# A change to a kernel

A Trainium2 kernel in Tile. Each change is traced through the code before it is run; then its result is given, and at the end why.

## The inputs

From the reference program:

~~~python
kernel_name = 'mk_adj_preln_d2_adj_64_eb52b3'
_drawn_inputs = setup_inputs
def setup_inputs(seed: int = 0):
    np.random.seed(seed)
    _w = jnp.asarray
    def _rec_inputs():
        import jax
        import jax.numpy as jnp
        _gk = jax.random.key(seed)
        x = -0.006082 + 1.001 * jax.random.normal(jax.random.fold_in(_gk, 1), (128, 128, 64), jnp.float32)
        _a = jax.random.bernoulli(jax.random.fold_in(_gk, 2), 0.0625, (128, 128, 128))
        _a = jnp.logical_or(_a, jnp.swapaxes(_a, -1, -2))
        _a = jnp.logical_or(_a, jnp.eye(128, dtype=bool))
        _af = _a.astype(jnp.float32)
        _af = _af * jax.random.uniform(jax.random.fold_in(_gk, 3), (128, 128, 128), jnp.float32, 0.05, 4.42607)
        adj = _af
        return x, adj
    x, adj = _rec_inputs()
    def _L0_gnn_setup():
        import jax, jax.numpy as jnp
        import numpy as np
        key = jax.random.key(seed)
        ks = jax.random.split(key, 6)
        B, N, F, H, O = (2, 512, 64, 192, 64)
        x = jax.random.normal(ks[0], (B, N, F), dtype=jnp.float32)
        adj = jax.random.normal(ks[1], (B, N, N), dtype=jnp.float32)
        W1 = jax.random.normal(ks[2], (2 * F, H), dtype=jnp.float32) * (1.0 / np.sqrt(2 * F))
        b1 = jax.random.normal(ks[3], (H,), dtype=jnp.float32) * 0.02
        W2 = jax.random.normal(ks[4], (H, O), dtype=jnp.float32) * (1.0 / np.sqrt(H))
        b2 = jax.random.normal(ks[5], (O,), dtype=jnp.float32) * 0.02
        return {'x': x, 'adj': adj, 'W1': W1, 'b1': b1, 'W2': W2, 'b2': b2}
    _L0_gnn_all = _L0_gnn_setup()
    _L0_gnn_in = {k: v for k, v in _L0_gnn_all.items() if k in ('W1', 'b1', 'W2', 'b2', )}
    del _L0_gnn_all
    def _L1_gnn_setup():
        import jax, jax.numpy as jnp
        import numpy as np
        B, N, F_IN, F_OUT = (32, 2048, 64, 64)
        key = jax.random.key(seed)
        k1, k2, k3 = jax.random.split(key, 3)
        vertices = jax.random.normal(k1, (B, N, F_IN), dtype=jnp.float32)
        g_mat = jax.random.uniform(k2, (B, N, N), dtype=jnp.float32)
        W = jax.random.normal(k3, (F_OUT, F_IN), dtype=jnp.float32) * (1.0 / np.sqrt(F_IN))
        return {'vertices': vertices, 'g_mat': g_mat, 'W': W}
    _L1_gnn_all = _L1_gnn_setup()
    _L1_gnn_in = {k: v for k, v in _L1_gnn_all.items() if k in ('W', )}
    del _L1_gnn_all
    return {
        "x": x,
        "adj": adj,
        "L0_gnn_W1": _L0_gnn_in["W1"],
        "L0_gnn_b1": _L0_gnn_in["b1"],
        "L0_gnn_W2": _L0_gnn_in["W2"],
        "L0_gnn_b2": _L0_gnn_in["b2"],
        "L1_gnn_W": _L1_gnn_in["W"],
    }
def setup_inputs(seed=0):
    import zlib
    import numpy as np
    out = dict(_drawn_inputs(seed))
    spreads = {}
    factors = {}
    for name, (base, spread) in spreads.items():
        noise = np.random.default_rng([zlib.crc32(name.encode()), seed]).standard_normal(out[name].shape)
        drawn = base * np.exp(spread * noise) if base else spread * noise
        out[name] = jnp.asarray(drawn.astype(out[name].dtype))
    for name, factor in factors.items():
        out[name] = (out[name] * factor).astype(out[name].dtype)
    return out
~~~

## The kernel

This version passes the check below. Parts that the changes do not touch are left out, as marked.

~~~python
from contextlib import ExitStack
import concourse.bass as bass
import concourse.tile as tile
from concourse import mybir
from concourse.masks import make_identity, make_upper_triangular
from concourse._compat import with_exitstack
F32 = mybir.dt.float32
F16 = mybir.dt.float16
BF16 = mybir.dt.bfloat16
I32 = mybir.dt.int32
AF = mybir.ActivationFunctionType
ALU = mybir.AluOpType
AX = mybir.AxisListType
PSUM = bass.MemoryType.PSUM
DRAM = bass.MemoryType.DRAM
P = 128
F = 64
H = 192
O = 64
EPS = 1e-5
G = 8
HG = 4
SIZES = (8, 24, 96)
ACT3 = (2,)
CAP = 8
RB = 47
BLK = ((0, 47), (47, 47), (94, 34))
SEGS = ((2, 106), (2, 72), (2, 38), (2, 20), (4, 8), (4, 2))
NT = 512
NEG = -32768.0
AT = dict(
    S2=(0.0, 1.0),
    S1B=(0.0, 1.0),
    S1A=(0.0, 1.0),
    permt=(0.25, 0.75),
    S4a=(0.3, 0.45, 0.7),
    S4b=(0.15, 0.45, 0.75),
    S4c=(0.5, 0.55, 0.65, 0.8, 0.9, 0.95),
    S0A1=(0.0, 0.4),
    S0B1=(0.4, 0.8),
    S1A1=(0.7, 0.8, 0.85, 0.9),
# ... lines 42 to 50 left out
def tile_kernel(ctx: ExitStack, tc: tile.TileContext, x, adj, W1, b1, W2, b2, W, out):
    nc = tc.nc
    B = x.shape[0]
    NGR = B // G
    NH = 2 * NGR
    sizes, left = [], B
# ... lines 57 to 61 left out
    first = [sum(sizes[:n]) // G for n in range(len(sizes))]
    batch_of = [n for n, z in enumerate(sizes) for _ in range(z // G)]
    const = ctx.enter_context(tc.tile_pool(name="const", bufs=1))
    dr = ctx.enter_context(tc.tile_pool(name="dr", bufs=2, space=DRAM))
    pctx = ctx.enter_context(ExitStack())
    pz = pctx.enter_context(tc.tile_pool(name="pz", bufs=3, space=PSUM))
    px = pctx.enter_context(tc.tile_pool(name="px", bufs=2, space=PSUM))
    def ct(shape, dt, name):
        return const.tile(shape, dt, tag=name, name=name)
    s0 = ctx.enter_context(tc.tile_pool(name="s0", bufs=2))
    prep = ctx.enter_context(tc.tile_pool(name="prep", bufs=1))
    work = ctx.enter_context(ExitStack())
    sp = work.enter_context(tc.tile_pool(name="sp", bufs=2))
    groups = [dict() for _ in range(NGR)]
    batches = [dict() for _ in sizes]
    def pt_(shape, dt, name, tag=None):
        return prep.tile(shape, dt, tag=tag or name, name=name)
    turn = [0, True]
    def misc(shape, dt, name):
        turn[0] += 1
        if turn[1] and turn[0] % 2:
            z = pz.tile([P, 2, 512], F32, tag="z", name=name)[:, 0, :]
            if dt != F32:
                z = z.bitcast(dt)
            n = 1
            for k in shape[1:]:
                n *= k
            z = z[0 : shape[0], 0:n]
            if len(shape) == 3:
                z = z.rearrange("p (a b) -> p a b", a=shape[1])
            elif len(shape) == 4:
                z = z.rearrange("p (a b c) -> p a b c", a=shape[1], b=shape[2])
            return z
        return px.tile(shape, dt, tag="px", name=name)
    ident = ct([P, P], F32, "ident")
# ... lines 97 to 101 left out
    nc.vector.memset(tri[0:64, 64:128], 0.0)
    nc.vector.scalar_tensor_tensor(tri, ident, POS0, tri, ALU.mult, ALU.add)
    half = ct([P, 2], F16, "half")
    nc.vector.memset(half, 0.0)
    nc.vector.memset(half[0:64, 0:1], 1.0)
    nc.vector.memset(half[64:128, 1:2], 1.0)
    iop = ct([P, 1], F32, "iop")
    nc.gpsimd.iota(iop, [[0, 1]], base=0, channel_multiplier=1, allow_small_or_imprecise_dtypes=True)
    ec = ct([P, 32], F16, "ec")
    nc.gpsimd.iota(ec, [[1, 32]], base=int(OV0 + POS0) + CAP + 1, channel_multiplier=0, allow_small_or_imprecise_dtypes=True)
    row16 = ct([P, P], F16, "row16")
    nc.gpsimd.iota(row16, [[1, P]], base=0, channel_multiplier=0, allow_small_or_imprecise_dtypes=True)
    big16 = ct([P, P], F16, "big16")
    nc.vector.tensor_scalar(big16, ident, 2048.0, None, ALU.mult)
    bd = ct([P, 3, G, G], F16, "bd")
    nc.gpsimd.memset(bd, 0.0)
    eps = ct([P, 1], F32, "eps")
    nc.gpsimd.memset(eps, EPS)
    seg_at, seg_e = [], []
    at = e = 0
    for c, w in SEGS:
        seg_at.append(at)
        seg_e.append(e)
        at += c * w
        e += c
    NE = e
    assert at <= NT
    NTU = at
    NM = 2 * CAP * P
    fli = ct([1, B], I32, "fli")
    tot = ct([1, 1], I32, "tot")
    flagD = tc.dram_tile([1, B], F32, name="flagD")
    def s0_load(t, i):
        d = groups[t]
        d["adj", i] = s0.tile([P, HG, P], F32, tag="adj", name=f"adj{t}_{i}", bufs=2)
        g = t * G + i * HG
        nc.sync.dma_start(d["adj", i], adj[g : g + HG].rearrange("b j k -> j b k"))
    def s0_adjt(t, i):
        d = groups[t]
        a = s0.tile([P, HG, P], F32, tag="adjT", name=f"adjT{t}_{i}", bufs=2)
        pt = misc([P, HG, P], F32, f"pt{t}_{i}")
        for q in range(HG):
            nc.tensor.transpose(pt[:, q, :], d["adj", i][:, q, :], ident)
        nc.scalar.activation(a, pt, AF.Copy)
        if i == 0:
            d["adjD"] = dr.tile([P, G, P], F32, tag="adjD", name=f"adjD{t}", bufs=NGR)
            d["WD"] = dr.tile([P, G, P], F16, tag="WD", name=f"WD{t}", bufs=NGR)
        nc.sync.dma_start(d["adjD"][:, i * HG : (i + 1) * HG, :], a)
        d["maskT", i] = s0.tile([P, HG, P], F16, tag="maskT", name=f"maskT{t}_{i}", bufs=2)
        nc.vector.tensor_scalar(d["maskT", i], a, 0.0, None, ALU.is_gt)
    def s0_w(t, i):
        d = groups[t]
        if t == 0:
            if i == 0:
                d["W"] = sp.tile([P, G, P], F16, tag="W", name=f"W{t}", bufs=2)
            w = d["W"][:, i * HG : (i + 1) * HG, :]
        else:
            w = s0.tile([P, HG, P], F16, tag="Ws", name=f"Ws{t}_{i}", bufs=2)
        pt = misc([P, HG, P], F32, f"pW{t}_{i}")
        for q in range(HG):
            nc.tensor.matmul(pt[:, q, :], d["maskT", i][:, q, :], tri, start=True, stop=True)
        nc.scalar.activation(w, pt, AF.Copy)
        if t > 0:
            nc.sync.dma_start(d["WD"][:, i * HG : (i + 1) * HG, :], w)
    def s0_x(t, i):
        n = batch_of[t]
        d, b, sb = groups[t], batches[n], sizes[n]
        k = t - first[n]
        if k == 0 and i == 0:
            b["X"] = s0.tile([P, sb, 2], F32, tag="X", name=f"X{t}", bufs=2)
        pt = misc([P, HG, 2], F32, f"pX{t}_{i}")
        for q in range(HG):
            nc.tensor.matmul(pt[:, q, :], d["maskT", i][:, q, :], half, start=True, stop=True)
        nc.vector.tensor_copy(b["X"][:, k * G + i * HG : k * G + (i + 1) * HG, :], pt)
    def s0_key(n):
        b, sb = batches[n], sizes[n]
        X = b["X"]
        T = s0.tile([P, sb, 2], F32, tag="T", name=f"T{n}", bufs=1)
        C = b["C"] = s0.tile([P, sb, 2], F32, tag="C", name=f"C{n}", bufs=1)
        nc.vector.tensor_scalar(T, X, float(CAP), float(CAP), ALU.max, ALU.subtract)
        nc.vector.tensor_scalar(C, X, float(CAP), None, ALU.min)
        b["f"] = s0.tile([P, sb], F16, tag="f", name=f"f{n}", bufs=2)
        nc.vector.tensor_scalar(b["f"], T[:, :, 0], OV0, None, ALU.add)
        o = b["o"] = s0.tile([P, sb], F32, tag="o", name=f"o{n}", bufs=1)
# ... lines 186 to 188 left out
        k1 = s0.tile([P, sb], F32, tag="k1", name=f"k1{n}", bufs=1)
        nc.vector.scalar_tensor_tensor(k1, C[:, :, 0], 16.0, C[:, :, 1], ALU.mult, ALU.add)
        nc.vector.scalar_tensor_tensor(k1, o, 256.0, k1, ALU.mult, ALU.add)
        key = s0.tile([P, sb], F32, tag="key", name=f"key{n}", bufs=1)
        nc.vector.tensor_scalar(key, k1, 128.0, iop, ALU.mult, ALU.add)
        pk = misc([sb, P], F32, f"pk{n}")
        nc.tensor.transpose(pk, key, ident)
        b["ks"] = s0.tile([sb, P], F32, tag="ks", name=f"ks{n}", bufs=1)
        nc.vector.tensor_copy(b["ks"], pk)
        b["st"] = s0.tile([sb, P], F32, tag="st", name=f"st{n}", bufs=1)
    def s0_sort(n, i):
        b = batches[n]
        s = b["st"][:, 8 * i : 8 * i + 8]
        nc.vector.max(out=s, in_=b["ks"])
        if i < P // 8 - 1:
            nc.vector.match_replace(
                out=b["ks"], in_to_replace=s, in_values=b["ks"], imm_value=-1.0
            )
    def s0_dec(n):
        b, sb = batches[n], sizes[n]
        ki = s0.tile([sb, P], I32, tag="ki", name=f"ki{n}", bufs=1)
        nc.vector.tensor_copy(ki, b["st"])
        di = s0.tile([sb, 4, P], I32, tag="di", name=f"di{n}", bufs=1)
# ... lines 212 to 217 left out
        df = s0.tile([sb, 4, P], F16, tag="df", name=f"df{n}", bufs=1)
        nc.vector.tensor_copy(df, di)
        b["df"] = df
        b["jD"] = dr.tile([sb, P], F16, tag="jD", name=f"jD{n}", bufs=2)
        nc.sync.dma_start(b["jD"], df[:, 0, :])
    def s0_ind(n, i):
        b, sb = batches[n], sizes[n]
        df = b["df"]
        if i == 0:
            b["ind"] = s0.tile([sb, NM + NT], F16, tag="ind", name=f"ind{n}", bufs=1)
            if NTU < NT:
                nc.vector.memset(b["ind"][:, NM + NTU :], 0.0)
        m = b["ind"][:, 0:NM].rearrange("p (e a r) -> p e a r", a=2, e=CAP)
        u = b["ind"][:, NM:]
        if i < CAP // 2:
            for e in (2 * i, 2 * i + 1):
                nc.vector.tensor_scalar(m[:, e, :, :], df[:, 1:3, :], float(e), None, ALU.is_le)
        else:
            i -= CAP // 2
            (c, w), a, e = SEGS[i], seg_at[i], seg_e[i]
            for k in range(c):
                nc.vector.tensor_scalar(
                    u[:, a + k * w : a + (k + 1) * w],
                    df[:, 3, 0:w],
                    float(e + k),
                    None,
                    ALU.is_le,
                )
    def s0_end(n):
        b, sb = batches[n], sizes[n]
        df = b["df"]
        if n > 0:
            b["iD"] = dr.tile([sb, NM + NT], F16, tag="iD", name=f"iD{n}", bufs=2)
            nc.sync.dma_start(b["iD"], b["ind"])
        else:
            for hf in range(2):
                r0 = 96 + hf * HG
                nc.sync.dma_start(MA[hf][2][r0 : r0 + HG, :], b["ind"][hf * HG : (hf + 1) * HG, :])
        dg = s0.tile([sb, P], BF16, tag="dg", name=f"dg{n}", bufs=1)
        nc.vector.tensor_tensor(dg, df[:, 1, :], df[:, 2, :], ALU.add)
        nc.vector.tensor_tensor(dg, dg, df[:, 3, :], ALU.add)
        b["gD"] = dr.tile([sb, P], BF16, tag="gD", name=f"gD{n}", bufs=2)
        nc.sync.dma_start(b["gD"], dg)
        over = s0.tile([sb, P], F16, tag="over", name=f"over{n}", bufs=1)
        nc.vector.tensor_tensor(over, df[:, 3, :], room[0:sb, :], ALU.subtract)
        fl = s0.tile([sb, 1], F32, tag="fl", name=f"fl{n}", bufs=1)
        nc.vector.tensor_reduce(fl, over, AX.X, ALU.max)
        g0 = first[n] * G
        nc.sync.dma_start(flagD[:, g0 : g0 + sb].rearrange("o g -> g o"), fl)
        if n == len(sizes) - 1:
            flf = s0.tile([1, B], F32, tag="flf", name="flf", bufs=1)
# ... lines 269 to 271 left out
    def s1_perm(t):
        d, b = groups[t], batches[batch_of[t]]
        i = t - first[batch_of[t]]
        jb = sp.tile([P, G, P], F16, tag="ov", name=f"jb{t}", bufs=1)
        nc.sync.dma_start(
            jb.rearrange("p g r -> p (g r)"),
            b["jD"][i * G : (i + 1) * G, :]
            .rearrange("g r -> (g r)")
            .unsqueeze(0)
            .to_broadcast([P, G * P]),
        )
        d["W"] = sp.tile([P, G, P], F16, tag="W", name=f"W{t}", bufs=2)
        nc.sync.dma_start(d["W"], d["WD"])
        d["perm"] = sp.tile([P, G, P], F16, tag="perm", name=f"perm{t}", bufs=2)
        nc.vector.tensor_scalar(d["perm"], jb, iop, None, ALU.is_equal)
    def s1_permt(t, i):
        d = groups[t]
        if i == 0:
            d["permT"] = sp.tile([P, G, P], BF16, tag="permT", name=f"permT{t}", bufs=2)
        pt = misc([P, HG, P], F16, f"pp{t}_{i}")
        for q in range(HG):
            nc.tensor.transpose(pt[:, q, :], d["perm"][:, i * HG + q, :], ident16)
        nc.scalar.activation(d["permT"][:, i * HG : (i + 1) * HG, :], pt, AF.Copy)
    def norm(src, name, n=G):
        shape = [P, n, F]
        def small(tag):
            return sp.tile([P, G], F32, tag=tag, name=f"{tag}{name}")[:, 0:n]
        def wide(tag):
            return sp.tile([P, G, F], F32, tag=tag, name=f"{tag}{name}", bufs=1)[:, 0:n, :]
        sm, mean = small("sm"), small("mean")
        nc.vector.tensor_reduce(sm, src, AX.X, ALU.add)
        nc.vector.tensor_scalar(mean, sm, 1.0 / F, None, ALU.mult)
        xc = wide("xc")
        nc.gpsimd.tensor_tensor(xc, src, mean.unsqueeze(2).to_broadcast(shape), ALU.subtract)
        sq = wide("sq")
        nc.scalar.activation(sq, xc, AF.Square)
        vs, sd, rs = small("vs"), small("sd"), small("rs")
        nc.vector.tensor_reduce(vs, sq, AX.X, ALU.add)
        nc.scalar.activation(sd, vs, AF.Sqrt, bias=eps, scale=1.0 / F)
        nc.vector.reciprocal(rs, sd)
        nc.gpsimd.tensor_tensor(xc, xc, rs.unsqueeze(2).to_broadcast(shape), ALU.mult)
        return xc
    def s1_load(t):
        d = groups[t]
        d["x"] = sp.tile([P, G, F], F32, tag="x", name=f"x{t}", bufs=1)
        nc.sync.dma_start(d["x"], x[t * G : (t + 1) * G].rearrange("b n f -> n b f"))
    def s1_norm(t):
        d = groups[t]
        xn = norm(d["x"], f"a{t}")
        d["hp"] = sp.tile([P, G, 2, F], F16, tag="hp", name=f"hp{t}", bufs=1)
        nc.scalar.activation(d["hp"][:, :, 0, :], xn, AF.Relu)
        nc.vector.scalar_tensor_tensor(
            d["hp"][:, :, 1, :], xn, 0.0, d["hp"][:, :, 0, :], ALU.max, ALU.subtract
        )
    def s1_ht(t, hf, q):
        d = groups[t]
        if q == 0:
            d["hT", hf] = sp.tile([P, HG, 2, P], F16, tag="hT", name=f"hT{t}_{hf}", bufs=2)
        pt = misc([P, 2, 2, P], F32, f"ph{t}_{hf}_{q}")
        for i in range(2):
            g = hf * HG + 2 * q + i
            l = d["hp"][:, g, :, :].rearrange("p a f -> p (a f)")
            nc.tensor.matmul(pt[:, i, 0, :], l, ident16, start=True, stop=True)
            nc.tensor.matmul(pt[:, i, 1, :], l, d["perm"][:, g, :], start=True, stop=True)
        nc.scalar.activation(d["hT", hf][:, 2 * q : 2 * q + 2, :, :], pt, AF.Copy)
    def s1_ac(t, hf, q):
        d = groups[t]
        if q == 0:
            d["pt", hf] = sp.tile([P, 2, 2, HG, H], F16, tag="pt", name=f"pt{t}_{hf}", bufs=3)
        o = d["pt", hf][:, :, :, q, :]
        pp = misc([P, 2, H], F32, f"pac{t}_{hf}_{q}")
        for i, w in ((0, wC), (1, wA)):
            for p in range(2):
                nc.tensor.matmul(
                    pp[:, i, :], d["hT", hf][:, q, i, :], w[:, p, :], start=p == 0, stop=p == 1
                )
        nc.scalar.activation(o[:, 0], pp, AF.Copy)
        nc.vector.tensor_tensor(o[:, 1], pp, o[:, 0], ALU.subtract)
    def s1_stack(t, hf):
        d, b = groups[t], batches[batch_of[t]]
        hh = 2 * t + hf
        src = d["pt", hf]
        cs = d["CS", hf] = sp.tile([P, 2, HG, H], F16, tag="CS", name=f"CS{t}_{hf}", bufs=3)
        for p in range(2):
            for kb in range(2):
                nc.sync.dma_start(
                    cs[p * 64 : (p + 1) * 64, kb, :, :], src[kb * 64 : (kb + 1) * 64, p, 0, :, :]
                )
            for i, (r0, n) in enumerate(BLK):
                nc.sync.dma_start(
                    AS[hh % 3][p * RB : p * RB + n, i, :, :], src[r0 : r0 + n, p, 1, :, :]
                )
    def s1_silence(t, hf):
        b = batches[batch_of[t]]
        hh = 2 * t + hf
        g0 = (t - first[batch_of[t]]) * G + hf * HG
        r0 = 96 + (hh % 3) * HG
        if t == 0:
            return
        nc.sync.dma_start(MA[hh % 2][2][r0 : r0 + HG, :], b["iD"][g0 : g0 + HG, :])
    def s2_wt(t):
        d, b = groups[t], batches[batch_of[t]]
        i = t - first[batch_of[t]]
        ov = sp.tile([P, G, P], F16, tag="ov", name=f"ov{t}", bufs=1)
        thr = POS0 + CAP + 1
        nc.vector.tensor_scalar(ov[:, :, 0:64], d["W"][:, :, 0:64], thr, OV0, ALU.is_ge, ALU.mult)
        nc.vector.scalar_tensor_tensor(
# ... lines 379 to 385 left out
        d["WT"] = sp.tile([P, G, P], F16, tag="WT", name=f"WT{t}", bufs=2)
        nc.vector.tensor_tensor(d["WT"], ov, d["W"], ALU.add)
    def s2_pos(t, hf, q):
        d = groups[t]
        if q == 0:
            d["pn", hf] = sp.tile([P, 2, HG, P], F16, tag="pn", name=f"pn{t}_{hf}", bufs=1)
        pt = misc([P, 2, 2, P], F32, f"pm{t}_{hf}_{q}")
        for i in range(2):
            g = hf * HG + 2 * q + i
            nc.tensor.matmul(pt[:, 0, i, :], d["W"][:, g, :], d["perm"][:, g, :], start=True, stop=True)
            nc.tensor.matmul(pt[:, 1, i, :], d["WT"][:, g, :], d["perm"][:, g, :], start=True, stop=True)
        nc.scalar.activation(d["pn", hf][:, :, 2 * q : 2 * q + 2, :], pt, AF.Copy)
        if q == 1:
            d["pm", hf] = sp.tile([P, 2, HG, P], F16, tag="pm", name=f"pm{t}_{hf}", bufs=2)
            for kb in range(2):
                for p in range(2):
                    nc.sync.dma_start(
                        d["pm", hf][p * 64 : (p + 1) * 64, kb, :, :],
                        d["pn", hf][kb * 64 : (kb + 1) * 64, 0, :, :],
                    )
    def s2_main(t, hf, b):
        d = groups[t]
        o = sp.tile([P, 2, 2, HG, P], F16, tag="OH", name=f"OH{t}_{hf}_{b}", bufs=8)
        d["OH", hf, b] = o
        for i in range(2):
            nc.vector.tensor_scalar(
                o[:, i], d["pm", hf], POS0 + 2 * b + i + 1, None, ALU.is_equal
            )
    def s2_tail(t, hf):
        d = groups[t]
        o = sp.tile([P, HG, NT], F16, tag="OH", name=f"OH{t}_{hf}_4", bufs=8)
# ... lines 417 to 439 left out
        m, u, _ = MA[(2 * t + hf) % 2]
# ... lines 441 to 480 left out
    def emit(ops_list):
        n = max(len(o) for o in ops_list)
        for i in range(n):
            for ops in ops_list:
                if i < len(ops):
                    o, l, r, st = ops[i]
                    nc.tensor.matmul(o, l, r, start=st, stop=i == len(ops) - 1)
    def bank(unit, b):
        t, hf, u = unit["id"]
        z = pz.tile([P, 2, 512], F32, tag="z", name=f"z{t}_{hf}_{u}_{b}")
# ... lines 491 to 501 left out
        if b < 2 or (b == 2 and u in ACT3):
            acc = sp.tile(
# ... lines 504 to 524 left out
    def fold(unit):
        t, hf, u = unit["id"]
        d = groups[t]
        if "F0" not in d:
            d["F0"] = sp.tile([P, G, P], F32, tag="F0", name=f"F0_{t}", bufs=1)
            d["F1"] = sp.tile([P, G // 2, P], F32, tag="F1", name=f"F1_{t}", bufs=1)
# ... lines 531 to 541 left out
    def s4_load(t, g0, n):
        d, b = groups[t], batches[batch_of[t]]
        i = (t - first[batch_of[t]]) * G + g0
        d["D"] = sp.tile([3, G, P], BF16, tag="D", name=f"D{t}_{g0}", bufs=1)
# ... lines 546 to 549 left out
        d["x1"] = sp.tile([P, G, F], F32, tag="x1", name=f"x1{t}_{g0}", bufs=2)
        i = t * G + g0
        nc.sync.dma_start(d["x1"][:, 0:n, :], x[i : i + n].rearrange("b n f -> n b f"))
        d["adjL"] = sp.tile([P, G, P], F32, tag="adjL", name=f"adjL{t}_{g0}", bufs=1)
        nc.sync.dma_start(d["adjL"][:, 0:n, :], d["adjD"][:, g0 : g0 + n, :])
    def s4_y(t, g0, n):
        d = groups[t]
        py = misc([P, n, O], F32, f"py{t}_{g0}")
        for g in range(n):
            o = py[:, g, :]
            if g % 2 == 0:
                q = (g0 + g) // 2
                nc.tensor.matmul(py[:, g : g + 2, :].rearrange("p g o -> p (g o)"), d["F1"][:, q, :], w2b, start=g == 0, stop=False)
            nc.tensor.matmul(o, d["F0"][:, g0 + g, :], w2a, start=False, stop=False)
            nc.tensor.matmul(o, d["D"][:, g, :], b2p[0:3, :], start=False, stop=g == n - 1)
        y = sp.tile([P, 3, 512], BF16, tag="y3", name=f"y3{t}_{g0}", bufs=1)
        r = sp.tile([P, 512], F32, tag="sq", name=f"yres{t}_{g0}", bufs=1)
        pf = py.rearrange("p g o -> p (g o)")
        c = slice(0, n * O)
        nc.scalar.activation(y[:, 0, c], pf, AF.Copy)
        nc.vector.tensor_tensor(r[:, c], pf, y[:, 0, c], ALU.subtract)
        nc.scalar.activation(y[:, 1, c], r[:, c], AF.Copy)
        nc.gpsimd.tensor_tensor(y[:, 2, c], r[:, c], y[:, 1, c], ALU.subtract)
        d["y3"] = y
    def s4_x1(t, g0, n):
        d = groups[t]
        pu = misc([P, n, F], F32, f"pu{t}_{g0}")
        for g in range(n):
            for p in range(3):
                nc.tensor.matmul(
                    pu[:, g, :],
                    d["permT"][:, g0 + g, :],
                    d["y3"][:, p, g * 64 : (g + 1) * 64],
                    start=p == 0,
                    stop=p == 2,
                )
        d["x1"] = d["x1"][:, 0:n, :]
        nc.vector.tensor_tensor(d["x1"], pu, d["x1"], ALU.add)
    def s4_norm(t, g0, n):
        d = groups[t]
        xn = norm(d["x1"], f"b{t}_{g0}", n)
        nc.scalar.activation(xn, xn, AF.Relu)
        d["h2"] = xn
    def s4_agg(t, g0, n):
        d = groups[t]
        pg = misc([P, n // 2, P], F32, f"pg{t}_{g0}")
        for g in range(n):
            s = slice((g % 2) * F, (g % 2 + 1) * F)
            nc.tensor.matmul(
                pg[s, g // 2, :], d["h2"][:, g, :], d["adjL"][:, g, :], start=True, stop=True
            )
        d["ag"] = sp.tile([P, G // 2, P], F32, tag="yT", name=f"ag{t}_{g0}", bufs=1)
        nc.scalar.activation(d["ag"][:, 0 : n // 2, :], pg, AF.Copy)
    def s4_out(t, g0, n):
        d = groups[t]
        po = misc([P, n // 2, P], F32, f"po{t}_{g0}")
        for q in range(n // 2):
            nc.tensor.matmul(po[:, q, :], d["ag"][:, q, :], wlt, start=True, stop=True)
        ot = d["x1"].rearrange("p g f -> p (g f)")
        nc.vector.tensor_tensor(ot, po.rearrange("p q r -> p (q r)"), ot, ALU.add)
        i = t * G + g0
        nc.sync.dma_start(out[i : i + n].rearrange("b n o -> n b o"), d["x1"])
    def r0_key(i):
        b = batches[0]
        d = groups[0]
        if i == 0:
            d["perm"] = sp.tile([P, G, P], F16, tag="perm", name="perm0", bufs=2)
        ac = s0.tile([P, 2, HG], F16, tag="kac", name=f"kac{i}", bufs=2)
        hs = slice(i * HG, (i + 1) * HG)
        C, o = b["C"], b["o"]
        nc.vector.scalar_tensor_tensor(ac[:, 0, :], o[:, hs], 16.0, C[:, hs, 0], ALU.mult, ALU.add)
        nc.vector.tensor_scalar(ac[:, 1, :], C[:, hs, 1], 128.0, iop, ALU.mult, ALU.add)
        key = s0.tile([P, HG], F32, tag="key0", name=f"key0{i}", bufs=2)
        nc.vector.scalar_tensor_tensor(key, ac[:, 0, :], 2048.0, ac[:, 1, :], ALU.mult, ALU.add)
        pk = misc([P, HG, P], F32, f"pkb{i}")
        for q in range(HG):
            for p, m in ((0, big16), (1, ident16)):
                nc.tensor.matmul(
                    pk[:, q, :],
                    ac[:, p, q : q + 1].to_broadcast([P, P]),
                    m,
                    start=q == 0 and p == 0,
                    stop=q == HG - 1 and p == 1,
                )
        cmp = s0.tile([P, HG, P], F16, tag="Ws", name=f"cmp{i}", bufs=2)
        nc.vector.tensor_tensor(cmp, pk, key.unsqueeze(2).to_broadcast([P, HG, P]), ALU.is_gt)
        rank = s0.tile([P, HG], F32, tag="rank", name=f"rank{i}", bufs=2)
        nc.vector.tensor_reduce(rank, cmp, AX.X, ALU.add)
        for q in range(HG):
            nc.vector.tensor_scalar(
                d["perm"][:, i * HG + q, :], row16, rank[:, q : q + 1], None, ALU.is_equal
            )
    def r0_counts():
        b, d = batches[0], groups[0]
        C, o = b["C"], b["o"]
        v = bd.rearrange("p q g m -> p q (g m)")
        n = G * G
        for q in range(2):
            nc.vector.tensor_copy(v[:, q, 0 : n : G + 1], C[:, :, q])
        nc.vector.tensor_copy(v[:, 2, 0 : n : G + 1], o)
        pd = misc([G, 3, P], F32, "pdf")
        for q in range(3):
            for g in range(G):
                nc.tensor.matmul(
                    pd[:, q, :],
                    bd[:, q, g, :],
                    d["perm"][:, g, :],
                    start=q == 0 and g == 0,
                    stop=q == 2 and g == G - 1,
                )
        df = s0.tile([G, 4, P], F16, tag="df", name="df0", bufs=1)
        nc.vector.tensor_copy(df[:, 1:4, :], pd)
        b["df"] = df
    def S0A(t):
        L = []
        for i in range(2):
            L.append(lambda i=i: s0_load(t, i))
            L.append(lambda i=i: s0_adjt(t, i))
            L.append(lambda i=i: s0_w(t, i))
            L.append(lambda i=i: s0_x(t, i))
        return L
    def S0B(n):
        L = []
        if n > 0:
            L = [lambda: s0_key(n)]
            for i in range(P // 8):
                L.append(lambda i=i: s0_sort(n, i))
            L.append(lambda: s0_dec(n))
        for i in range(CAP // 2 + len(SEGS)):
            L.append(lambda i=i: s0_ind(n, i))
        L.append(lambda: s0_end(n))
        return L
    def S1A(t):
        return [
            lambda: s1_load(t),
            lambda: s1_perm(t),
            lambda: s1_norm(t),
            lambda: s2_wt(t),
        ]
    def S1B(t, hf):
        L = []
        for q in range(HG // 2):
            L.append(lambda q=q: s1_ht(t, hf, q))
        for q in range(HG):
            L.append(lambda q=q: s1_ac(t, hf, q))
        L.append(lambda: s1_stack(t, hf))
        return L
    def S2(t, hf):
        L = [lambda: s1_silence(t, hf)]
        for q in range(HG // 2):
            L.append(lambda q=q: s2_pos(t, hf, q))
        for b in range(4):
            L.append(lambda b=b: s2_main(t, hf, b))
        L.append(lambda: s2_tail(t, hf))
        return L
    def S4(t, g0=0, n=G):
        fs = (s4_load, s4_y, s4_x1, s4_norm, s4_agg, s4_out)
        return [lambda f=f: f(t, g0, n) for f in fs]
    def run(L):
        for f in L:
            f()
    for i in range(2):
        s0_load(0, i)
    s1_load(0)
    AS = [ct([P, 3, HG, H], F16, f"AS{i}") for i in range(3)]
    for t in AS:
        nc.gpsimd.memset(t[0:64], 0.0)
    def quiet_rows(i):
        nc.scalar.activation(
            AS[i][96:128],
            ident[96:128, 96 + i * HG : 96 + (i + 1) * HG]
            .unsqueeze(1)
            .unsqueeze(3)
            .to_broadcast([32, 3, HG, H]),
            AF.Copy,
            scale=NEG,
        )
    quiet_rows(0)
    wa = pt_([P, H], F32, "wa")
    wb = pt_([P, H], F32, "wb")
    w1 = pt_([P, H], F32, "w1")
    b1b = pt_([P, H], F32, "b1b")
    nc.sync.dma_start(w1, W1)
    nc.sync.dma_start(b1b, b1.unsqueeze(0).to_broadcast([P, H]))
    for i in range(2):
        s = slice(i * F, (i + 1) * F)
        nc.sync.dma_start(wb[s, :], W1[F : 2 * F, :])
        nc.sync.dma_start(wa[s, :], W1[0:F, :])
    for i in range(2):
        s0_adjt(0, i)
        s0_x(0, i)
        s0_w(0, i)
    s0_key(0)
    for i in range(2):
        r0_key(i)
    s1_norm(0)
    s2_wt(0)
    eights = pt_([P, 1], F32, "eights")
    nc.vector.memset(eights, 8.0)
    aw = pt_([P, H], F32, "aw")
    nc.vector.scalar_tensor_tensor(aw, w1, -1.0, w1, ALU.mult, ALU.max)
    pb = misc([P, H], F32, "pb")
    nc.tensor.matmul(pb, eights.to_broadcast([P, P]), aw, start=True, stop=True)
    nc.vector.scalar_tensor_tensor(aw, b1b, -1.0, b1b, ALU.mult, ALU.max)
    nc.vector.tensor_tensor(aw, pb, aw, ALU.add)
    nc.vector.tensor_scalar(aw, aw, 2.0**-100, None, ALU.max)
    ex = aw.bitcast(I32)
    nc.vector.tensor_scalar(ex, ex, 0x7F800000, None, ALU.bitwise_and)
    sc = pt_([P, H], F32, "sc")
    nc.vector.tensor_scalar(sc.bitcast(I32), ex, -1.0, float(267 << 23), ALU.mult, ALU.add)
    def split2(hi, lo, src):
        nc.vector.tensor_copy(hi, src)
        nc.vector.tensor_tensor(lo, src, hi, ALU.subtract)
    wA = ct([P, 2, H], F16, "wA")
    wC = ct([P, 2, H], F16, "wC")
    nc.vector.tensor_tensor(wa, wa, wb, ALU.add)
    nc.vector.tensor_tensor(wa, wa, sc, ALU.mult)
    split2(wA[:, 0, :], wA[:, 1, :], wa)
    nc.vector.scalar_tensor_tensor(wb, wb, -1.0, sc, ALU.mult, ALU.mult)
    split2(wC[:, 0, :], wC[:, 1, :], wb)
    nc.vector.tensor_tensor(b1b, b1b, sc, ALU.mult)
    bh = pt_([P, 2, H], F16, "bh")
    split2(bh[:, 0, :], bh[:, 1, :], b1b)
    bpat = pt_([P, H], F16, "bpat")
    nc.vector.tensor_scalar(bpat, bh[:, 0, :], ident[:, 2 * RB : 2 * RB + 1], None, ALU.mult)
    nc.vector.scalar_tensor_tensor(
        bpat, bh[:, 1, :], ident[:, 2 * RB + 1 : 2 * RB + 2], bpat, ALU.mult, ALU.add
    )
    def bias_rows(t):
        nc.vector.tensor_copy(
            t[64:96], bpat[64:96, :].unsqueeze(1).unsqueeze(1).to_broadcast([32, 3, HG, H])
        )
    bias_rows(AS[0])
    pat = pt_([P, P], F16, "pat")
    ones2 = pt_([P, 1], F32, "ones2")
    nc.vector.tensor_tensor(
        ones2, ident[:, 2 * RB : 2 * RB + 1], ident[:, 2 * RB + 1 : 2 * RB + 2], ALU.add
    )
    for c0, n in BLK:
        nc.vector.tensor_tensor(pat[:, c0 : c0 + n], ident[:, 0:n], ident[:, RB : RB + n], ALU.add)
    nc.vector.tensor_scalar(pat, pat, ones2, None, ALU.add)
    MA = []
    for i in range(2):
        t = ct([P, NM + NT], F16, f"MA{i}")
        nc.vector.tensor_copy(
            t[:, 0:NM].rearrange("p (a r) -> p a r", r=P),
            pat.unsqueeze(1).to_broadcast([P, 2 * CAP, P]),
        )
        u = t[:, NM:]
        for (c, w), a in zip(SEGS, seg_at):
            nc.vector.tensor_copy(
                u[:, a : a + c * w].rearrange("p (c w) -> p c w", c=c),
                pat[:, 0:w].unsqueeze(1).to_broadcast([P, c, w]),
            )
        MA.append((t[:, 0:NM].rearrange("p (a r) -> p a r", r=P), u, t))
    for q in range(HG // 2):
        s2_pos(0, 0, q)
    r0_counts()
    run(S1B(0, 0))
    room = ct([P, P], F16, "room")
    nc.vector.memset(room, 0.0)
    for c, w in SEGS:
        nc.vector.tensor_scalar(room[:, 0:w], room[:, 0:w], float(c), None, ALU.add)
    run(S0B(0))
    run(S2(0, 0)[1 + HG // 2 :])
    for i in (1, 2):
        quiet_rows(i)
        bias_rows(AS[i])
    run(S1B(0, 1))
    b2b = pt_([P, O], F32, "b2b")
    w2a = ct([P, O], F32, "w2a")
    w2b = ct([P, P], F32, "w2b")
    wl = pt_([P, P], F32, "wl", "wb")
    wlt = ct([P, P], F32, "wlt")
    nc.vector.memset(w2b, 0.0)
    nc.vector.memset(wl, 0.0)
    nc.sync.dma_start(b2b, b2.unsqueeze(0).to_broadcast([P, O]))
    nc.sync.dma_start(w2a, W2[0:P, :])
    for i in range(2):
        s = slice(i * F, (i + 1) * F)
        nc.sync.dma_start(w2b[s, s], W2[P:H, :])
        nc.sync.dma_start(wl[s, s], W)
    si = pt_([P, P + P], F32, "si", "w1")
    nc.vector.tensor_scalar(si.bitcast(I32)[:, 0:H], ex, 1.0, float(13 << 23), ALU.mult, ALU.subtract)
    nc.vector.tensor_copy(si[:, H:], si[:, P:H])
# ... lines 835 to 858 left out
    plan = [[] for _ in range(NH)]
    def put(hh, L, at):
        plan[hh] += list(zip(at, L))
    def even(n, a=0.0, b=1.0):
        return [a + (b - a) * (i + 0.5) / n for i in range(n)]
    for hh in range(NH):
        t, hf = divmod(hh, 2)
        if hh + 1 < NH:
            L = S2((hh + 1) // 2, (hh + 1) % 2)
            put(hh, L, even(len(L), *AT["S2"]))
        if hh + 2 < NH and hh > 0:
            L = S1B((hh + 2) // 2, (hh + 2) % 2)
            put(hh, L, even(len(L), *AT["S1B"]))
        if hf == 1 and t + 2 < NGR:
            L = S1A(t + 2)
            put(hh, L, even(len(L), *AT["S1A" if t + 2 != first[-1] else "S1A2"]))
        if hf == 0:
            put(hh, [lambda t=t, i=i: s1_permt(t, i) for i in range(2)], AT["permt"])
        if t > 0:
            L = S4(t - 1)
            if hf == 0:
                put(hh, L[:3], AT["S4a"])
            else:
                put(hh, L[3:], AT["S4b"])
        if hh == NH - 1:
            put(hh, S4(t, 0, HG), AT["S4c"])
    if len(sizes) > 1:
        L = [f for t in range(first[1], first[1] + sizes[1] // G) for f in S0A(t)]
        put(0, L, even(len(L), *AT["S0A1"]))
        L = S0B(1)
        put(0, L, even(len(L), *AT["S0B1"]))
        put(0, S1A(1), AT["S1A1"])
        L = S1B(1, 0)
        put(0, L, even(len(L), *AT["S1B1"]))
    if len(sizes) > 2:
        L = [f for t in range(first[2], NGR) for f in S0A(t)]
        h1 = AT["h1"]
        for i in range(h1):
            k0, k1 = (j * len(L) // h1 for j in (i, i + 1))
            M = L[k0:k1]
            put(1 + i, M, even(len(M), *AT["S0A2"]))
        L = S0B(2)
        put(h1 + 1, L, even(len(L), *AT["S0B2"]))
    prev = None
    for t in range(NGR):
        for hf in range(2):
            merged = sorted(plan[2 * t + hf], key=lambda a: a[0])
            steps = []
            for u in range(3):
# ... lines 908 to 926 left out
    fb = ctx.enter_context(tc.tile_pool(name="fb", bufs=1))
    pf = ctx.enter_context(tc.tile_pool(name="pf", bufs=1, space=PSUM))
    pj = ctx.enter_context(tc.tile_pool(name="pj", bufs=2, space=PSUM))
    def ft(shape, name, dt=F32, bufs=1):
        return fb.tile(shape, dt, tag=name, name=f"fb_{name}", bufs=bufs)
    def dense_norm(src, h):
        sm = ft([P, 1], "sm")
        nc.vector.tensor_reduce(sm, src, AX.X, ALU.add)
# ... lines 935 to 937 left out
        sq = ft([P, F], "sq")
# ... lines 939 to 942 left out
        nc.scalar.activation(sd, vs, AF.Sqrt, bias=eps, scale=1.0 / F)
# ... lines 944 to 946 left out
    def dense(g):
# ... lines 948 to 966 left out
        pa = pf.tile([P, P], F32, tag="pa", name="fb_pa")
# ... lines 968 to 970 left out
        pa = pf.tile([P, P], F32, tag="pa", name="fb_pa2")
# ... lines 972 to 976 left out
        pb = pf.tile([P, 2, H], F32, tag="pb", name="fb_pb")
        nc.tensor.matmul(pb[:, 0, :], hT, wsum, start=True, stop=True)
        nc.tensor.matmul(pb[:, 1, :], hT, wlow, start=True, stop=True)
        A = ft([P, H], "A")
        nc.vector.tensor_tensor(A, pb[:, 0, :], bias1, ALU.add)
        C = ft([P, H], "C")
        nc.vector.tensor_copy(C, pb[:, 1, :])
        hm0 = pf.tile([P, P], F32, tag="hm0", name="fb_hm0")
        hm1 = pf.tile([F, P], F32, tag="hm1", name="fb_hm1")
        for j in range(P):
            z = pj.tile([P, H], F32, tag="z", name=f"fb_z{j}")
# ... lines 988 to 997 left out
        py = pf.tile([P, P], F32, tag="pa", name="fb_py")
# ... lines 999 to 1005 left out
        pg = pf.tile([P, P], F32, tag="pa", name="fb_pg")
# ... lines 1007 to 1009 left out
        po = pf.tile([P, P], F32, tag="pa", name="fb_po")
# ... lines 1011 to 1020 left out
_INS = ["x", "adj", "L0_gnn_W1", "L0_gnn_b1", "L0_gnn_W2", "L0_gnn_b2", "L1_gnn_W"]
_OUTS = [((128, 128, 64), "float32")]
def kernel(**inputs):
# ... lines 1024 to 1030 left out
    for name in _INS:
        a = _np.ascontiguousarray(inputs[name])
        arrays[f"in_{name}_dram"] = a
        args.append(nc.dram_tensor(f"in_{name}_dram", a.shape, _mybir.dt.from_np(a.dtype), kind="ExternalInput").ap())
    for i, (shape, dtype) in enumerate(_OUTS):
        dt = _mybir.dt.from_np(_np.dtype(dtype))
        args.append(nc.dram_tensor(f"out_{i}_dram", shape, dt, kind="ExternalOutput").ap())
# ... lines 1038 to 1043 left out
~~~

## The check

Each version is built for the chip and then run in the instruction-level simulator with its race detector on. The run must end, and the outputs must be finite and agree with the reference within bounds. A version can fail by a data race, a semaphore race, a deadlock, NaN or inf, wrong values, a read of memory that it has not written, or a refusal by the build. The simulator fills memory that was never written with NaN and refuses most reads of bytes that still belong to an earlier tile. Tile gives a tile its slot at its first write; tiles of one tag take their slots in the order in which the code first writes them, while other ready work may be reordered; a deadlock over slots is found when the kernel is built.

## Change 1, to the kernel above

~~~diff
--- before.py
+++ after.py
@@ -31,8 +31,8 @@
 AT = dict(
     S2=(0.0, 1.0),
     S1B=(0.0, 1.0),
-    S1A=(0.0, 1.0),
-    permt=(0.25, 0.75),
+    S1A=(0.2, 1.0),
+    permt=(0.05, 0.15),
     S4a=(0.3, 0.45, 0.7),
     S4b=(0.15, 0.45, 0.75),
     S4c=(0.5, 0.55, 0.65, 0.8, 0.9, 0.95),
@@ -113,6 +113,8 @@
     nc.gpsimd.iota(row16, [[1, P]], base=0, channel_multiplier=0, allow_small_or_imprecise_dtypes=True)
     big16 = ct([P, P], F16, "big16")
     nc.vector.tensor_scalar(big16, ident, 2048.0, None, ALU.mult)
+    one16 = ct([P, 1], F16, "one16")
+    nc.vector.memset(one16, 1.0)
     bd = ct([P, 3, G, G], F16, "bd")
     nc.gpsimd.memset(bd, 0.0)
     eps = ct([P, 1], F32, "eps")
@@ -235,6 +237,14 @@
         else:
             i -= CAP // 2
             (c, w), a, e = SEGS[i], seg_at[i], seg_e[i]
+            if c * w < 40:
+                nc.vector.tensor_tensor(
+                    u[:, a : a + c * w].rearrange("g (c w) -> g c w", c=c),
+                    df[:, 3, 0:w].unsqueeze(1).to_broadcast([sb, c, w]),
+                    row16[0:sb, e : e + c].unsqueeze(2).to_broadcast([sb, c, w]),
+                    ALU.is_le,
+                )
+                return
             for k in range(c):
                 nc.vector.tensor_scalar(
                     u[:, a + k * w : a + (k + 1) * w],
@@ -287,7 +297,7 @@
     def s1_permt(t, i):
         d = groups[t]
         if i == 0:
-            d["permT"] = sp.tile([P, G, P], BF16, tag="permT", name=f"permT{t}", bufs=2)
+            d["permT"] = sp.tile([P, G, P], F32, tag="permT", name=f"permT{t}", bufs=1)
         pt = misc([P, HG, P], F16, f"pp{t}_{i}")
         for q in range(HG):
             nc.tensor.transpose(pt[:, q, :], d["perm"][:, i * HG + q, :], ident16)
@@ -319,10 +329,9 @@
         d = groups[t]
         xn = norm(d["x"], f"a{t}")
         d["hp"] = sp.tile([P, G, 2, F], F16, tag="hp", name=f"hp{t}", bufs=1)
-        nc.scalar.activation(d["hp"][:, :, 0, :], xn, AF.Relu)
-        nc.vector.scalar_tensor_tensor(
-            d["hp"][:, :, 1, :], xn, 0.0, d["hp"][:, :, 0, :], ALU.max, ALU.subtract
-        )
+        nc.scalar.activation(xn, xn, AF.Relu)
+        nc.scalar.activation(d["hp"][:, :, 0, :], xn, AF.Copy)
+        nc.gpsimd.tensor_tensor(d["hp"][:, :, 1, :], xn, d["hp"][:, :, 0, :], ALU.subtract)
     def s1_ht(t, hf, q):
         d = groups[t]
         if q == 0:
@@ -358,7 +367,7 @@
                     cs[p * 64 : (p + 1) * 64, kb, :, :], src[kb * 64 : (kb + 1) * 64, p, 0, :, :]
                 )
             for i, (r0, n) in enumerate(BLK):
-                nc.sync.dma_start(
+                (nc.gpsimd if hh == 0 else nc.sync).dma_start(
                     AS[hh % 3][p * RB : p * RB + n, i, :, :], src[r0 : r0 + n, p, 1, :, :]
                 )
     def s1_silence(t, hf):
@@ -562,27 +571,15 @@
                 nc.tensor.matmul(py[:, g : g + 2, :].rearrange("p g o -> p (g o)"), d["F1"][:, q, :], w2b, start=g == 0, stop=False)
             nc.tensor.matmul(o, d["F0"][:, g0 + g, :], w2a, start=False, stop=False)
             nc.tensor.matmul(o, d["D"][:, g, :], b2p[0:3, :], start=False, stop=g == n - 1)
-        y = sp.tile([P, 3, 512], BF16, tag="y3", name=f"y3{t}_{g0}", bufs=1)
-        r = sp.tile([P, 512], F32, tag="sq", name=f"yres{t}_{g0}", bufs=1)
-        pf = py.rearrange("p g o -> p (g o)")
-        c = slice(0, n * O)
-        nc.scalar.activation(y[:, 0, c], pf, AF.Copy)
-        nc.vector.tensor_tensor(r[:, c], pf, y[:, 0, c], ALU.subtract)
-        nc.scalar.activation(y[:, 1, c], r[:, c], AF.Copy)
-        nc.gpsimd.tensor_tensor(y[:, 2, c], r[:, c], y[:, 1, c], ALU.subtract)
-        d["y3"] = y
+        d["y"] = sp.tile([P, G, O], F32, tag="y", name=f"y{t}_{g0}", bufs=1)
+        nc.scalar.activation(d["y"][:, 0:n, :], py, AF.Copy)
     def s4_x1(t, g0, n):
         d = groups[t]
         pu = misc([P, n, F], F32, f"pu{t}_{g0}")
         for g in range(n):
-            for p in range(3):
-                nc.tensor.matmul(
-                    pu[:, g, :],
-                    d["permT"][:, g0 + g, :],
-                    d["y3"][:, p, g * 64 : (g + 1) * 64],
-                    start=p == 0,
-                    stop=p == 2,
-                )
+            nc.tensor.matmul(
+                pu[:, g, :], d["permT"][:, g0 + g, :], d["y"][:, g, :], start=g == 0, stop=g == n - 1
+            )
         d["x1"] = d["x1"][:, 0:n, :]
         nc.vector.tensor_tensor(d["x1"], pu, d["x1"], ALU.add)
     def s4_norm(t, g0, n):
@@ -632,9 +629,12 @@
                     stop=q == HG - 1 and p == 1,
                 )
         cmp = s0.tile([P, HG, P], F16, tag="Ws", name=f"cmp{i}", bufs=2)
-        nc.vector.tensor_tensor(cmp, pk, key.unsqueeze(2).to_broadcast([P, HG, P]), ALU.is_gt)
+        nc.vector.tensor_tensor(cmp, pk, key.unsqueeze(2).to_broadcast([P, HG, P]), ALU.is_lt)
+        pr = misc([P, HG], F32, f"prk{i}")
+        for q in range(HG):
+            nc.tensor.matmul(pr[:, q : q + 1], cmp[:, q, :], one16, start=q == 0, stop=q == HG - 1)
         rank = s0.tile([P, HG], F32, tag="rank", name=f"rank{i}", bufs=2)
-        nc.vector.tensor_reduce(rank, cmp, AX.X, ALU.add)
+        nc.vector.tensor_copy(rank, pr)
         for q in range(HG):
             nc.vector.tensor_scalar(
                 d["perm"][:, i * HG + q, :], row16, rank[:, q : q + 1], None, ALU.is_equal
@@ -658,15 +658,20 @@
                     stop=q == 2 and g == G - 1,
                 )
         df = s0.tile([G, 4, P], F16, tag="df", name="df0", bufs=1)
-        nc.vector.tensor_copy(df[:, 1:4, :], pd)
+        nc.scalar.activation(df[:, 1:4, :], pd, AF.Copy)
         b["df"] = df
-    def S0A(t):
-        L = []
-        for i in range(2):
-            L.append(lambda i=i: s0_load(t, i))
-            L.append(lambda i=i: s0_adjt(t, i))
-            L.append(lambda i=i: s0_w(t, i))
-            L.append(lambda i=i: s0_x(t, i))
+    def S0A(ts):
+        U = [(t, i) for t in ts for i in range(2)]
+        L = [lambda u=u: s0_load(*u) for u in U[:2]]
+        for k, u in enumerate(U):
+            L.append(lambda u=u: s0_adjt(*u))
+            if k + 2 < len(U):
+                L.append(lambda u=U[k + 2]: s0_load(*u))
+            if k > 0:
+                L.append(lambda u=U[k - 1]: s0_w(*u))
+                L.append(lambda u=U[k - 1]: s0_x(*u))
+        L.append(lambda: s0_w(*U[-1]))
+        L.append(lambda: s0_x(*U[-1]))
         return L
     def S0B(n):
         L = []
@@ -711,20 +716,20 @@
     for i in range(2):
         s0_load(0, i)
     s1_load(0)
+    warm = pt_([P, 1], F32, "warm")
+    nc.scalar.activation(warm, eps, AF.Sqrt)
     AS = [ct([P, 3, HG, H], F16, f"AS{i}") for i in range(3)]
-    for t in AS:
-        nc.gpsimd.memset(t[0:64], 0.0)
-    def quiet_rows(i):
-        nc.scalar.activation(
-            AS[i][96:128],
-            ident[96:128, 96 + i * HG : 96 + (i + 1) * HG]
-            .unsqueeze(1)
-            .unsqueeze(3)
-            .to_broadcast([32, 3, HG, H]),
-            AF.Copy,
-            scale=NEG,
-        )
-    quiet_rows(0)
+    nc.gpsimd.memset(AS[0][0:64], 0.0)
+    nc.scalar.activation(
+        AS[0][96:128],
+        ident[96:128, 96 : 96 + HG].unsqueeze(1).unsqueeze(3).to_broadcast([32, 3, HG, H]),
+        AF.Copy,
+        scale=NEG,
+    )
+    nc.gpsimd.memset(AS[1], 0.0)
+    nc.sync.dma_start(AS[2], AS[1])
+    for i in (1, 2):
+        nc.sync.dma_start(AS[i][96 + i * HG : 96 + (i + 1) * HG], AS[0][96 : 96 + HG])
     wa = pt_([P, H], F32, "wa")
     wb = pt_([P, H], F32, "wb")
     w1 = pt_([P, H], F32, "w1")
@@ -747,27 +752,28 @@
     eights = pt_([P, 1], F32, "eights")
     nc.vector.memset(eights, 8.0)
     aw = pt_([P, H], F32, "aw")
-    nc.vector.scalar_tensor_tensor(aw, w1, -1.0, w1, ALU.mult, ALU.max)
+    nc.scalar.activation(aw, w1, AF.Abs)
+    ab = pt_([P, H], F32, "sc")
+    nc.scalar.activation(ab, b1b, AF.Abs)
     pb = misc([P, H], F32, "pb")
     nc.tensor.matmul(pb, eights.to_broadcast([P, P]), aw, start=True, stop=True)
-    nc.vector.scalar_tensor_tensor(aw, b1b, -1.0, b1b, ALU.mult, ALU.max)
-    nc.vector.tensor_tensor(aw, pb, aw, ALU.add)
+    nc.vector.tensor_tensor(aw, pb, ab, ALU.add)
     nc.vector.tensor_scalar(aw, aw, 2.0**-100, None, ALU.max)
     ex = aw.bitcast(I32)
     nc.vector.tensor_scalar(ex, ex, 0x7F800000, None, ALU.bitwise_and)
     sc = pt_([P, H], F32, "sc")
     nc.vector.tensor_scalar(sc.bitcast(I32), ex, -1.0, float(267 << 23), ALU.mult, ALU.add)
     def split2(hi, lo, src):
-        nc.vector.tensor_copy(hi, src)
-        nc.vector.tensor_tensor(lo, src, hi, ALU.subtract)
+        nc.scalar.activation(hi, src, AF.Copy)
+        nc.gpsimd.tensor_tensor(lo, src, hi, ALU.subtract)
     wA = ct([P, 2, H], F16, "wA")
     wC = ct([P, 2, H], F16, "wC")
-    nc.vector.tensor_tensor(wa, wa, wb, ALU.add)
+    nc.gpsimd.tensor_tensor(wa, wa, wb, ALU.add)
     nc.vector.tensor_tensor(wa, wa, sc, ALU.mult)
     split2(wA[:, 0, :], wA[:, 1, :], wa)
     nc.vector.scalar_tensor_tensor(wb, wb, -1.0, sc, ALU.mult, ALU.mult)
     split2(wC[:, 0, :], wC[:, 1, :], wb)
-    nc.vector.tensor_tensor(b1b, b1b, sc, ALU.mult)
+    nc.gpsimd.tensor_tensor(b1b, b1b, sc, ALU.mult)
     bh = pt_([P, 2, H], F16, "bh")
     split2(bh[:, 0, :], bh[:, 1, :], b1b)
     bpat = pt_([P, H], F16, "bpat")
@@ -775,11 +781,11 @@
     nc.vector.scalar_tensor_tensor(
         bpat, bh[:, 1, :], ident[:, 2 * RB + 1 : 2 * RB + 2], bpat, ALU.mult, ALU.add
     )
-    def bias_rows(t):
-        nc.vector.tensor_copy(
-            t[64:96], bpat[64:96, :].unsqueeze(1).unsqueeze(1).to_broadcast([32, 3, HG, H])
+    for t in AS:
+        nc.sync.dma_start(
+            t[2 * RB : 2 * RB + 2].rearrange("p b g h -> p (b g) h"),
+            bpat[2 * RB : 2 * RB + 2, :].unsqueeze(1).to_broadcast([2, 3 * HG, H]),
         )
-    bias_rows(AS[0])
     pat = pt_([P, P], F16, "pat")
     ones2 = pt_([P, 1], F32, "ones2")
     nc.vector.tensor_tensor(
@@ -791,30 +797,27 @@
     MA = []
     for i in range(2):
         t = ct([P, NM + NT], F16, f"MA{i}")
+        MA.append((t[:, 0:NM].rearrange("p (a r) -> p a r", r=P), t[:, NM:], t))
+    m, u, t = MA[0]
+    nc.vector.tensor_copy(m, pat.unsqueeze(1).to_broadcast([P, 2 * CAP, P]))
+    for (c, w), a in zip(SEGS, seg_at):
         nc.vector.tensor_copy(
-            t[:, 0:NM].rearrange("p (a r) -> p a r", r=P),
-            pat.unsqueeze(1).to_broadcast([P, 2 * CAP, P]),
+            u[:, a : a + c * w].rearrange("p (c w) -> p c w", c=c),
+            pat[:, 0:w].unsqueeze(1).to_broadcast([P, c, w]),
         )
-        u = t[:, NM:]
-        for (c, w), a in zip(SEGS, seg_at):
-            nc.vector.tensor_copy(
-                u[:, a : a + c * w].rearrange("p (c w) -> p c w", c=c),
-                pat[:, 0:w].unsqueeze(1).to_broadcast([P, c, w]),
-            )
-        MA.append((t[:, 0:NM].rearrange("p (a r) -> p a r", r=P), u, t))
+    nc.sync.dma_start(MA[1][2][:, 0 : NM + NTU], t[:, 0 : NM + NTU])
     for q in range(HG // 2):
         s2_pos(0, 0, q)
     r0_counts()
     run(S1B(0, 0))
+    if len(sizes) > 1:
+        run(S0A(range(first[1], first[1] + sizes[1] // G)))
     room = ct([P, P], F16, "room")
     nc.vector.memset(room, 0.0)
     for c, w in SEGS:
         nc.vector.tensor_scalar(room[:, 0:w], room[:, 0:w], float(c), None, ALU.add)
     run(S0B(0))
     run(S2(0, 0)[1 + HG // 2 :])
-    for i in (1, 2):
-        quiet_rows(i)
-        bias_rows(AS[i])
     run(S1B(0, 1))
     b2b = pt_([P, O], F32, "b2b")
     w2a = ct([P, O], F32, "w2a")
@@ -872,7 +875,7 @@
         if hf == 1 and t + 2 < NGR:
             L = S1A(t + 2)
             put(hh, L, even(len(L), *AT["S1A" if t + 2 != first[-1] else "S1A2"]))
-        if hf == 0:
+        if hf == 1:
             put(hh, [lambda t=t, i=i: s1_permt(t, i) for i in range(2)], AT["permt"])
         if t > 0:
             L = S4(t - 1)
@@ -883,15 +886,13 @@
         if hh == NH - 1:
             put(hh, S4(t, 0, HG), AT["S4c"])
     if len(sizes) > 1:
-        L = [f for t in range(first[1], first[1] + sizes[1] // G) for f in S0A(t)]
-        put(0, L, even(len(L), *AT["S0A1"]))
         L = S0B(1)
         put(0, L, even(len(L), *AT["S0B1"]))
         put(0, S1A(1), AT["S1A1"])
         L = S1B(1, 0)
         put(0, L, even(len(L), *AT["S1B1"]))
     if len(sizes) > 2:
-        L = [f for t in range(first[2], NGR) for f in S0A(t)]
+        L = S0A(range(first[2], NGR))
         h1 = AT["h1"]
         for i in range(h1):
             k0, k1 = (j * len(L) // h1 for j in (i, i + 1))
~~~

### Trace

1. The diff, in order:
- `AT`: S1A now starts at 0.2, permt moves to 0.05 and 0.15.
- `one16` [P,1] F16, memset to 1.
- `s0_ind`: a single `tensor_tensor` for segments with `c * w < 40`.
- `permT`: F32 with bufs=1.
- `s1_norm`: in-place Relu, then an ACT copy and a GpSimd subtract.
- `s1_stack`: the AS DMAs issue from gpsimd when hh == 0.
- `s4_y`/`s4_x1`: tile `y` F32 and one matmul per graph.
- `r0_key`: `is_lt` plus a matmul with `one16` into `pr`.
- `r0_counts`: the copy moves to ACT.
- `S0A(ts)`: software pipelined.
- `warm`: a Sqrt.
- AS setup: memsets, DMAs of quiet rows, bias by DMA.
- Weight prep moves to ACT and GpSimd.
- MA[1] is filled by DMA from MA[0].
- S0A for batch 1 runs before the loop.
- `s1_permt` goes to hf == 1.

2. permT and its timing. Bytes: before, 8*128*2*2 = 4096; after, 8*128*4*1 = 4096. Does one slot suffice? `s1_permt(t)` writes in half 2t+1 at 0.05 and 0.15. `s4_x1(t)` reads in half 2t+2 at 0.7, and the next write is in half 2t+3. In the last half `S4(t, 0, HG)` has its x1 at 0.65, after 0.15. The slot turns over in order. Does `perm` survive until the read? `s1_perm(t+2)` is item 1 of 4 from 0.2 to 1.0, so at 0.5, after 0.15. S1A2 is in omitted lines, so t = 2 cannot be fixed by number.

3. `s0_ind`. seg_e is 0, 2, 4, 6, 8, 12 and seg_at is 0, 212, 356, 432, 472, 504, ending at 512. Only (4,8) and (4,2) have products below 40. `row16[0:sb, 8:12]` holds 8..11 and `row16[0:sb, 12:16]` holds 12..15, the same as `float(e + k)`. Both inputs are SBUF from partition 0, so the same quadrant. Equal results.

4. `s1_norm`. relu(xn) minus its F16 part equals the old `max(xn,0) - hp0`. GpSimd touches only SBUF here.

5. `s4_x1`. pu is [P,8,64] F32 = 2048 bytes, one bank. g = 0 starts and clears the bits of the bank; g = 1..7 find clear bits on their own columns and overwrite, which is the Trainium skill's rule on PSUM accumulation. Each column range gets exactly one matmul. Both operands are F32 and `y` is written over 0:n. With n = 4 the same holds. Values are a row selection of y. This closes.

6. `r0_key`. Does the changed comparison still give the rank? pk[m, r] is key_r on every partition. cmp[p,q,r] = key_r < key_p. The matmul sums over p: out[r, q] = count of p with key_p > key_r. The old reduce gave, for p, the count of r with key_r > key_p. The two are the same number, landing on partition r. Four columns of pr, start at q = 0 only, disjoint columns. `one16` is set earlier. This closes.

7. `S0A`. With U = (1,0),(1,1),(2,0)...: loads U0, U1; adjt U0; load U2 (slot of U0, already read); adjt U1; load U3; w and x of U0; adjt U2 writes the maskT slot of U0 after its readers. Middle trip k = 3: adjt U3 takes the slot of U1, whose w and x ran at k = 2. Last trip: w and x of U[-1] follow the loop. X is created by U0's `s0_x` before any other slice. adjD and WD are created in adjt at i == 0. For batch 2 the list has 24*4 = 96 entries, as before. The lambdas made in loops bind by default argument. This closes.

8. AS setup, by rows. Who writes every row of each AS tile?
- AS[1]: `nc.gpsimd.memset(AS[1], 0.0)`, all rows. AS[2]: a full copy of AS[1]. Quiet rows 100:104 and 104:108 come from AS[0] rows 96:100, where row 96+g carries NEG in graph g. This agrees with the old diagonal.
- AS[0]: memset covers 0:64, the activation covers 96:128, the bias DMA covers `t[2 * RB : 2 * RB + 2]` = 94:96.
- That leaves 64:94 of AS[0] to `s1_stack`, which writes `AS[hh % 3][p * RB : p * RB + n, i]`. For i = 0 and 1, n = 47: rows 0:47 and 47:94. For i = 2, n = 34: rows 0:34 and 47:81.
So in block i = 2, rows 81:94 of AS[0] get no write.

9. Was this closed before? The removed `bias_rows` wrote `t[64:96]` from `bpat[64:96]`, which is zero except at 94 and 95; those zeros covered rows 81..93 of block 2. The new DMA carries two rows only. Every other hh with hh % 3 == 0 writes the same row ranges, so the gap never fills.

10. Are rows 81:94 of block 2 read? The consuming matmul's lines are left out. The layout settles most of it: block 2 needs data rows 0:34 and 47:81, bias rows 94 and 95, and quiet rows from 96 on (`r0 = 96 + ...`). All are contracted by the mask `MA`, whose tiles span 128 partitions and whose `pat` adds `ones2` at 94 and 95. One contiguous contraction from 0 past 96 includes 81..93. The mask there is 0 for the columns of block 2, since `ident[:, RB : RB + 34]` ends at row 80. Zero times NaN is NaN, so the zero mask does not hide it.

11. When? Unit 0 of hh = 0 uses AS[0], so the first pair matmuls on block 2 contract those rows. const is the first pool and AS[0] has its own tag, so the bytes were never another tile's; the fill is NaN. It spreads over the columns of block 2 in PSUM and on to ACT, fold and output.

12. Remaining places. `ab` uses tag `sc`; its one reader `aw = pb + ab` precedes the write of `sc`. `split2` gives the same values on ACT and GpSimd, all in SBUF. MA[1] receives 0:NM+NTU = 0:2560, the whole width; the silence rows are written afterwards in `s0_end` and `s1_silence`. `warm` reads `eps`, already set. `pd` has G partitions and ACT may read PSUM. The gpsimd DMAs do not cast, and the completion wait on them is Tile's as on sync. None fails.

13. Weighing. The gap in AS[0] block 2, rows 81:94, holds on every schedule and is met in the first half. It is a missing write; as the memory is fresh and filled with NaN rather than owned by an earlier tile, the expected first sign is NaN in the matmul result, with a report as a never-written read the close alternative. The forecast is a failure by NaN.

Verdict before the run: it produces NaN or inf (chance of passing: 6 in 100).

### Result

The version read memory that it had not written, or went out of bounds.

~~~text
RuntimeError: Attempt to read data for sbuf tensor AS0_120 (id: 23) accessed memory that's partially uninitialized
~~~

## Trying a fix

Steps 8 to 11 already found this: AS0 in the message is AS[0], whose block i = 2 has rows 81:94 unwritten. The line nc.gpsimd.memset(AS[0][0:64], 0.0) must reach row 96; the bias DMA can then stay two rows. AS[1] and AS[2] need nothing.

~~~diff
--- before.py
+++ after.py
@@ -720,5 +720,5 @@
     nc.scalar.activation(warm, eps, AF.Sqrt)
     AS = [ct([P, 3, HG, H], F16, f"AS{i}") for i in range(3)]
-    nc.gpsimd.memset(AS[0][0:64], 0.0)
+    nc.gpsimd.memset(AS[0][0:96], 0.0)
     nc.scalar.activation(
         AS[0][96:128],
~~~

With rows 0:96 zeroed and 96:128 written by the activation, every byte of AS[0] is initialised. The bias DMA and s1_stack come later in the code and overlap the memset, so Tile orders them after it. Rows 81:94 of block 2 are zero, as before the change. No tile or byte of space is added. What remains is a later fault that the first one hid, perhaps in the moved permT or batch 1 steps. Chance of passing: 88 in 100.

The patched version passed the check.

The run confirms that zeroing rows 64:96 of `AS[0]` removes the refused read; the patched version was not run on a chip. It is a cure. "must reach row 96" is false: row 94 is enough, since the bias DMA writes 94:96. The memset now covers rows that this DMA also writes, so the DMA waits for it. Copying `bpat[64:96]` to `t[64:96]` by the bias DMA, ahead of `s1_stack`, is another place to mend.

## Why change 1 failed

The rule comes from the message: in the simulator a matmul may not read bytes that no instruction has written, even where a zero mask multiplies them. Before the change, the 32-row `bias_rows` fill supplied the zeros that the short last block of `BLK` leaves to others.

On a chip (not run), `pat` is zero in rows 81 to 93 for block 2's columns. Finite stale bytes would therefore vanish, while a NaN or inf pattern would spread. The code does not settle what those bytes hold.

The trace in hindsight. The cause was right, but the first symptom was not. Steps 8 and 9 decided it, and a recount gives the same rows.

Step 13 is false: "the expected first sign is NaN in the matmul result". The message refuses a "partially uninitialized" read, before any NaN result is reported. Step 13 had named this as the close alternative. Step 11's account of NaN spreading on to the output, and the verdict of NaN or inf, fall with it, since the run stopped at the read.

Steps 10 and 11 infer the reading matmul and its place in the first half from left-out lines. The message confirms a read of the gap's tile, but not which instruction makes it. Step 2 left S1A2 open. The patched version keeps that code unchanged, so its pass settles it in the simulator.

To carry over. When a wide fill of constant rows is narrowed to the rows that carry data, list the writers of every row that is read, per block, using the shortest block's length.
